# A change to a kernel

A Trainium2 kernel in raw Bass. Each change is traced through the code before it is run; then its result is given, and at the end why.

## The inputs

From the reference program:

~~~python
kernel_name = 'mk_xattn_ffn_d4_seqx_r4_22c72f'
~~~

The reference program's inputs, by name, type and shape:

~~~text
x: float32 [8, 256, 256]
ctx_768: float32 [8, 256, 192]
mask_BxS2_bf1: bool [8, 256]
L0_xattn_Wq: float32 [256, 256]
L0_xattn_Wk: float32 [192, 256]
L0_xattn_Wv: float32 [192, 256]
L0_xattn_Wo: float32 [256, 256]
L0_ffn_Wr: float32 [256, 8]
L0_ffn_W1: float32 [8, 256, 1024]
L0_ffn_W2: float32 [8, 1024, 256]
L1_xattn_Wv: float32 [128, 256]
L1_xattn_bv: float32 [128]
L1_xattn_Wt: float32 [128, 192]
L1_xattn_bt: float32 [128]
L1_ffn_wqkv: float32 [2, 256, 1536]
L1_ffn_q_scale: float32 [2, 64]
L1_ffn_k_scale: float32 [2, 64]
L1_ffn_wo: float32 [2, 512, 256]
L1_ffn_ln_g: float32 [2, 256]
L1_ffn_ln_b: float32 [2, 256]
L1_ffn_w1: float32 [2, 256, 1364]
L1_ffn_b1: float32 [2, 1364]
L1_ffn_w2: float32 [2, 682, 256]
L1_ffn_b2: float32 [2, 256]
L2_xattn_Wq: float32 [256, 256]
L2_xattn_bq: float32 [256]
L2_xattn_Wk: float32 [192, 256]
L2_xattn_bk: float32 [256]
L2_xattn_Wv: float32 [192, 256]
L2_xattn_bv: float32 [256]
L2_xattn_Wo: float32 [256, 256]
L2_xattn_bo: float32 [256]
L2_xattn_scale: float32 [1]
L2_ffn_Wg: float32 [256, 8]
L2_ffn_W1: float32 [8, 256, 1024]
L2_ffn_b1: float32 [8, 1024]
L2_ffn_W2: float32 [8, 1024, 256]
L2_ffn_b2: float32 [8, 256]
L2_ffn_Ws1: float32 [256, 1024]
L2_ffn_bs1: float32 [1024]
L2_ffn_Ws2: float32 [1024, 256]
L2_ffn_bs2: float32 [256]
L3_xattn_Wq: float32 [256, 256]
L3_xattn_Wk: float32 [192, 256]
L3_xattn_Wv: float32 [192, 256]
L3_xattn_Wo: float32 [256, 256]
L3_xattn_bo: float32 [256]
L3_ffn_router_weight: float32 [16, 256]
L3_ffn_router_bias: float32 [16]
L3_ffn_w_gate: float32 [16, 128, 256]
L3_ffn_w_up: float32 [16, 128, 256]
L3_ffn_w_down: float32 [16, 256, 128]
~~~

## The kernel

This version passes the check below. Parts that the changes do not touch are left out, as marked.

~~~python
from contextlib import ExitStack
import numpy as np
import concourse.bass as bass
from concourse import mybir
F32 = mybir.dt.float32
BF16 = mybir.dt.bfloat16
F32R = mybir.dt.float32r
U8, U32, I32 = mybir.dt.uint8, mybir.dt.uint32, mybir.dt.int32
ALU = mybir.AluOpType
ACT = mybir.ActivationFunctionType
AX_X = mybir.AxisListType.X
ds = bass.ds
P = 128
B, S, D = 8, 256, 256
T = B * S
NT = T // P
KD = D // P
DC = 192
KC = [P, DC - P]
GROUP = 512
# ... lines 21 to 24 left out
HEADS, HD, SLOT = 16, 16, 32
# ... lines 26 to 31 left out
DEPTH, LH, LD, WIN = 2, 8, 64, 128
INNER = LH * LD
HID = int(D * 4 * 2 / 3)
HC_FF = -(-HID // P)
HPAD = HC_FF * P
QK_SCALE = 8.0
SIGNALS = """dve_step dve_pair pool_step variance powered normed turned xT_put kept mask_step ctx_staged qk_proj
qk_put v_proj v_put scored max_put max_turned q_topped scored_T exped weighed summed o_normed o_turned o_put y_done
y_added logits logitsT_put shifted chosen counted h_done h_put gated expert_used squared sq_summed rooted z_staged
# ... lines 41 to 47 stand in the diff
upper_max_in lower_max_sent upper_max_sent""".split()
START = 8
class Signal:
    def __init__(self, sem, base):
        self.sem, self.base = sem, base
    def __call__(self, n):
        return self.sem, self.base + n
    def spent(self, n):
        self.base += n
class Steps:
    def __init__(self, count, i=0, per=0):
        self.count, self.at, self.n = count, i * per, 0
# ... lines 60 to 62 left out
    def settle(self, eng):
        eng.wait_ge(*self.count(self.at + self.n))
# ... lines 65 to 69 left out
        self.nc, self.ctx, self.dram, self.counts, self.tensors = nc, ctx, dram, {}, 0
# ... lines 71 to 74 left out
        self.xT = self.sb("xn_T", [P, KD, T])
        self.xn = self.sb("xn_tok", [P, NT, D])
        self.ctxT = self.sb("ctx_T", [P, 2, T])
# ... lines 78 to 83 left out
        self.ps = ctx.enter_context(nc.psum_tensor("ps", [P, 8, 512], F32))
    def sb(self, name, shape, dt=F32, ctx=None):
        self.tensors += 1
        return (ctx or self.ctx).enter_context(self.nc.sbuf_tensor(f"{name}_{self.tensors}", shape, dt))
    def sig(self, name):
        return self.counts[name]
# ... lines 90 to 128 left out
class Moments:
    def __init__(self, c, sb, shape):
        self.nc = c.nc
        self.sum, self.diff, self.square, self.scaled, self.mean, self.total = (
            sb("mo_" + n, shape) for n in ("sum", "diff", "square", "scaled", "mean", "total"))
    def join(self, dve, step, at, means, squares, quarter, mean, total):
        nc, (m0, m1), (q0, q1) = self.nc, means, squares
        diff, scaled, both, square = self.diff[at], self.scaled[at], self.sum[at], self.square[at]
# ... lines 137 to 142 left out
def norm_phase(c, transposed=True, fetch=None):
    nc, ctx = c.nc, ExitStack()
    stepped, variance, powered = c.sig("dve_step"), c.sig("variance"), c.sig("powered")
    normed, turned, put = c.sig("normed"), c.sig("turned"), c.sig("xT_put")
    RING = 4
    count = [0]
    with ctx:
        def sb(name, shape):
            return c.sb("ln_" + name, shape, ctx=ctx)
# ... lines 152 to 155 left out
        def _(dve):
            step = Steps(stepped)
            for lo, hi in NORM_GROUPS:
                st, at = c.stats[:, lo:hi], (slice(None), slice(lo, hi))
# ... lines 160 to 164 left out
            for n, (lo, hi) in enumerate(NORM_GROUPS):
                dve.wait_ge(*powered(n + 1))
                for t in range(lo, hi):
                    nc.vector.tensor_scalar(c.xn[:, t], c.x[:, t], moments.mean[:, t:t + 1], rstd[:, t:t + 1],
                                            ALU.subtract, ALU.mult).then_inc(normed.sem, 1)
# ... lines 170 to 180 left out
        if transposed:
            @block.tensor
            def _(pe):
                for t in range(NT):
                    if t >= RING:
                        pe.wait_ge(*put(t - RING + 1))
                    pe.wait_ge(*normed(t + 1))
# ... lines 188 to 198 left out
    for sgn, n in ((variance, len(NORM_GROUPS)), (powered, len(NORM_GROUPS)), (normed, NT)):
# ... lines 200 to 203 left out
def shifted_norm_phase(c, z, zstats, w_in, affine, fetch):
    nc, ctx = c.nc, ExitStack()
    stepped, halves, shifted = c.sig("dve_step"), c.sig("halves_joined"), c.sig("halves_shifted")
    variance, powered = c.sig("variance"), c.sig("powered")
    raised, raised_put, first_set, first_made = c.sig("stats_raised"), c.sig("raised_put"), c.sig("first_set"), c.sig(
        "first_made")
    normed, turned, put = c.sig("normed"), c.sig("turned"), c.sig("xT_put")
    RING, H = 4, D // 2
    S_BANK, R_BANK, F_BANK = 5, 6, 5
    count = [0]
    with ctx:
        def sb(name, shape):
            return c.sb("sn_" + name, shape, ctx=ctx)
# ... lines 217 to 222 left out
        def _(dve):
# ... lines 224 to 230 left out
            at = (slice(None), slice(None))
# ... lines 232 to 237 left out
            for n, (lo, hi) in enumerate(NORM_GROUPS):
# ... lines 239 to 242 left out
                for t in range(lo, hi):
                    nc.vector.tensor_scalar(zn[:, t, 0:H], z[:, t, 0:H], mr[:, 0, t:t + 1], mr[:, 1, t:t + 1],
                                            ALU.subtract, ALU.mult)
                    nc.vector.tensor_scalar(zn[:, t, H:D], z[:, t, H:D], up[:, 0, t:t + 1], up[:, 1, t:t + 1],
                                            ALU.subtract, ALU.mult).then_inc(normed.sem, 1)
# ... lines 248 to 261 left out
        def _(pe):
# ... lines 263 to 278 left out
            for t in range(NT):
                if t >= RING:
                    pe.wait_ge(*put(t - RING + 1))
                pe.wait_ge(*normed(t + 1))
# ... lines 283 to 287 left out
            nc.tensor.matmul(c.ps[:, F_BANK, 0:B], c.ones[0:1, :], first[:], start=True, stop=True
                             ).then_inc(first_made.sem, 1)
        @block.scalar
        def _(act):
# ... lines 292 to 294 left out
            for t in range(NT):
# ... lines 296 to 298 left out
                put_half(c.xT[:, 1, t * P + 1:t * P + 1 + n], c.ps[:, t % RING, P:P + n], 1).then_inc(put.sem, 1)
            act.wait_ge(*first_made(1))
            put_half(c.xT[:, 1].rearrange("p (b s) -> p b s", s=S)[:, :, 0], c.ps[:, F_BANK, 0:B], 1)
    stepped.spent(count[0])
    for sgn, n in ((halves, 1), (shifted, 1), (variance, len(NORM_GROUPS)), (powered, len(NORM_GROUPS)),
                   (raised, len(NORM_GROUPS)), (raised_put, len(NORM_GROUPS)), (normed, NT), (turned, NT), (put, NT),
                   (first_set, 1), (first_made, 1)):
        sgn.spent(n)
def xattn_phase(c, tag, masked=False, scale=0.25, biased=False, scale_in=False):
    nc, ctx, dram = c.nc, ExitStack(), c.dram
# ... lines 309 to 312 left out
    (loaded, mstep, k_proj, k_put, k_rest, q_proj, q_put, q_rest, stepped, variance, powered, normed, turned, x_put, v_proj, v_put, scored, max_put, max_turned, topped, scored_T, exped, weighed, o_put, o_turned, inverted, o_normed, on_turned, on_put, y_done, y_added, bias_added) = (
        c.sig(n) for n in names)
# ... lines 315 to 318 left out
    max_in = [c.sig("lower_max_in"), c.sig("upper_max_in")]
    PAIRS, HALF, CH, HPCH, SLOTS = HEADS // 2, HEADS // 2, 4, 4, 8
    K_BUFS, Q_BUFS, STEPS = 4, 3, HEADS // 2
# ... lines 322 to 327 stand in the diff
    ROWS_S = ROWS_M + 1
    K_LOADS = 6 + 2 * masked
# ... lines 330 to 336 stand in the diff
        khl, qhl = sb("khl", [P, 2, KD, S], F32R), sb("qhl", [P, 2, KD, S], F32R)
        ks, qs = sb("ks", [P, K_BUFS, PAIRS, S], F32R), sb("qs", [P, Q_BUFS, PAIRS, S], F32R)
        xs = sb("row", [P, 4, D])
        rstd, var = sb("rstd", [P, NT]), sb("var", [P, NT])
        moments = Moments(c, sb, [P, NT])
        mean = moments.mean
# ... lines 343 to 349 stand in the diff
        ctx_in = [c.sig("first_context_in"), c.sig("context_in")]
# ... lines 351 to 357 stand in the diff
        S_BANK, M_BANK, O_BANK, Y_BANK, W_BANK = 0, 3, 5, 6, 7
        @block.gpsimd
        def _(pool):
            if masked:
# ... lines 362 to 365 left out
            if masked:
                pool.wait_ge(*mask_in(16))
                nc.gpsimd.tensor_scalar(mask[:], mask8[0:1], -1.0, HUGE, ALU.add, ALU.mult).then_inc(rows_masked.sem, 1)
                pool.wait_ge(*rows_masked(1))
                pool.wait_ge(*any_key(1))
# ... lines 371 to 386 stand in the diff
            if masked:
# ... lines 388 to 394 stand in the diff
                sp.dma_start(c.ctxT[:, :, lo:hi], dram["ctxT"][:, :, lo:hi]).then_inc(ctx_in[0].sem, 16)
# ... lines 396 to 409 stand in the diff
                sp.wait_ge(*k_rest(b + 1))
                sp.dma_start(dram["x_keys"][b].rearrange("(a p) t -> p a t", p=P),
# ... lines 412 to 416 left out
            def stack_keys(b):
# ... lines 418 to 421 left out
                for j in range(2):
                    for n, part in enumerate((0, 0, 1)):
                        at = 64 * j + HD * n
                        sp.dma_start(ks[at:at + HD, b % K_BUFS].bitcast(F32), parts[part, j]
                                     ).then_inc(k_in[b % 3].sem, 16)
                    if masked:
                        at = 64 * j + 3 * HD
# ... lines 429 to 431 left out
            def stack_queries(b):
# ... lines 433 to 436 left out
                for j in range(2):
                    for n, part in enumerate((0, 1, 0)):
                        at = 64 * j + HD * n
                        sp.dma_start(qs[at:at + HD, b % Q_BUFS].bitcast(F32), parts[part, j]
                                     ).then_inc(q_in[b % 2].sem, 16)
            send_keys(0)
            send_queries(0)
            if masked:
# ... lines 445 to 451 stand in the diff
            send_keys(1)
            send_queries(1)
# ... lines 454 to 457 left out
            if masked:
# ... lines 459 to 471 left out
        def _(pe):
            def turn_rows(b):
                if masked and b == 0:
                    pe.wait_ge(*ident_in(16))
                pe.wait_ge(*normed(b + 1))
                if b < 3:
# ... lines 478 to 483 stand in the diff
                                                  xs[:, 2 * (b % 2) + t, k * P:(k + 1) * P], c.ident[:])
                ins.then_inc(turned.sem, 1)
            def project_keys(b):
# ... lines 487 to 516 stand in the diff
                ins = nc.tensor.matmul(c.ps[:, M_BANK + h % 2, qt * S:(qt + 1) * S],
                                       qs[r:r + ROWS_M, b % Q_BUFS, n, qt * P:(qt + 1) * P],
                                       ks[r:r + ROWS_M, b % K_BUFS, n], start=True, stop=True)
                if qt:
                    ins.then_inc(scored.sem, 1)
            def score_T(b, n, h, kt):
                r = 64 * (h % 2)
                ins = nc.tensor.matmul(c.ps[:, S_BANK + (HEADS * b + n) % 3, kt * S:(kt + 1) * S],
# ... lines 525 to 553 left out
            def weigh(b, ch):
                pe.wait_ge(*exped(HEADS * b + HPCH * (ch + 1)))
                pe.wait_ge(*o_put(CH * b + ch))
# ... lines 557 to 565 left out
            def turn_out(b, qt):
                pe.wait_ge(*o_put(CH * b + CH))
# ... lines 568 to 571 left out
                for ch in range(CH):
                    ins = nc.tensor.transpose(c.ps[:, Y_BANK, ch * P:(ch + 1) * P],
                                              ot[:, b % 2, ch, qt * P:(qt + 1) * P], c.ident[:])
                ins.then_inc(o_turned.sem, 1)
            def turn_back(b):
                pe.wait_ge(*o_normed(2 * b + 2))
                pe.wait_ge(*topped(min(2 * b + 5, 2 * B)))
                for k in range(KD):
                    for qt in range(2):
                        ins = nc.tensor.transpose(c.ps[:, Y_BANK, k * S + qt * P:k * S + (qt + 1) * P],
# ... lines 582 to 599 stand in the diff
            project_queries(1)
            pe.wait_ge(*rows_set(16 * 2 * (1 + masked)))
# ... lines 602 to 608 stand in the diff
                elif k == 5:
                    project_keys(2)
                elif k == 7:
# ... lines 612 to 645 left out
            weigh(B - 1, CH - 1)
# ... lines 647 to 649 left out
            output(B - 1)
        @block.scalar
        def _(act):
# ... lines 653 to 659 stand in the diff
                if masked:
                    ins = nc.scalar.activation(khl[:, 0], bank, ACT.Identity, scale=anyk[:, b:b + 1])
                else:
                    ins = nc.scalar.copy(khl[:, 0], bank)
                ins.then_inc(k_put.sem, 1)
            def lead_queries(b):
                act.wait_ge(*q_proj(b + 1))
# ... lines 667 to 673 left out
            def put_values(b):
                act.wait_ge(*v_proj(b + 1))
                act.wait_ge(*weighed(CH * (b - 1)))
                nc.scalar.copy(va[:, b % 2, :, :, 0:HD],
                               c.ps[:, W_BANK].rearrange("p (k h d) -> p k h d", k=2, h=HEADS)).then_inc(v_put.sem, 1)
            def put_maxima(b, half):
                act.wait_ge(*max_turned(2 * b + half + 1))
                act.wait_ge(*max_in[half](32 * b))
                nc.scalar.copy(mxT[0:HALF, half], c.ps[0:HALF, Y_BANK, 0:S]).then_inc(topped.sem, 1)
# ... lines 683 to 686 left out
            def top_queries(b, half):
                act.wait_ge(*max_sent[half](16 * b + 16))
                for j in range(2):
                    at = 64 * j + MAX_AT
                    act.dma_start(qs[at:at + 1, b % Q_BUFS, 4 * half:4 * half + 4].bitcast(F32),
                                  dram["x_maxima"][b:b + 1, half, 4 * j:4 * j + 4]).then_inc(max_in[half].sem, 16)
            def weights(b, n):
                h = n ^ 1
                act.wait_ge(*scored_T(HEADS * b + n + 1))
                act.wait_ge(*weighed(CH * b + h // HPCH - 1))
                nc.scalar.activation(pT[:, h % SLOTS].rearrange("p k q -> p (k q)"),
                                     c.ps[:, S_BANK + (HEADS * b + n) % 3], ACT.Exp).then_inc(exped.sem, 1)
            def put_o(b, ch):
                act.wait_ge(*weighed(CH * b + ch + 1))
                if ch == 0:
                    act.wait_ge(*o_turned(2 * b - 2))
                nc.scalar.copy(ot[:, b % 2, ch], c.ps[:, O_BANK, 0:S]).then_inc(o_put.sem, 1)
# ... lines 704 to 710 stand in the diff
                at = 64 * j + MAX_AT
                act.dma_start(ks[at:at + 1].bitcast(F32).rearrange("p n g s -> p (n g) s"),
                              consts[:, 0:1].to_broadcast([1, K_BUFS * PAIRS, S])).then_inc(rows_set.sem, 16)
# ... lines 714 to 719 stand in the diff
            lead_keys(0)
            put_rows(0)
            lead_queries(0)
# ... lines 723 to 767 left out
        def _(dve):
            bank = c.ps[:, W_BANK].rearrange("p (c t) -> p c t", c=KD)
            chain = Steps(stepped)
            def find_moments(n):
# ... lines 772 to 777 left out
                st, at = c.stats[:, lo:hi], (slice(None), slice(lo, hi))
# ... lines 779 to 783 left out
            def normalise_rows(b):
                dve.wait_ge(*powered(1 if 2 * b < GROUPS[0][1] else 2))
                dve.wait_ge(*turned(b - 1))
                for t in range(2):
                    n = 2 * b + t
                    ins = nc.vector.tensor_scalar(xs[:, 2 * (b % 2) + t], c.x[:, n], mean[:, n:n + 1],
                                                  rstd[:, n:n + 1], ALU.subtract, ALU.mult)
                ins.then_inc(normed.sem, 1)
            if masked:
# ... lines 793 to 807 stand in the diff
                    ins = nc.vector.scalar_tensor_tensor(khl[:, 1], bank, anyk[:, b:b + 1], khl[:, 0].bitcast(F32),
                                                         ALU.mult, ALU.subtract)
                else:
                    ins = nc.vector.tensor_tensor(khl[:, 1], bank, khl[:, 0].bitcast(F32), ALU.subtract)
# ... lines 812 to 829 left out
            def normalise_out(b, qt):
                dve.wait_ge(*o_turned(2 * b + qt + 1))
# ... lines 832 to 834 left out
                nc.vector.reciprocal(rec[:, qt], heads[:, :, HD]).then_inc(inverted.sem, 1)
                dve.wait_ge(*inverted(2 * b + qt + 1))
# ... lines 837 to 839 left out
            def add(b):
                dve.wait_ge(*y_done(b + 1))
                if biased:
                    dve.wait_ge(*bias_added(b + 1))
                xb = c.x[:, 2 * b:2 * b + 2].rearrange("p t d -> p (t d)")
                nc.vector.tensor_tensor(xb, xb, c.ps[:, Y_BANK], ALU.add).then_inc(y_added.sem, 1)
            def measure(b):
                dve.wait_ge(*y_added(b + 1))
                for t in range(2):
# ... lines 849 to 858 stand in the diff
                maximum(0, h)
                if h == 11:
# ... lines 861 to 870 stand in the diff
                    elif k == 2 and b:
                        normalise_out(b - 1, 0)
                    elif k == 3:
# ... lines 874 to 877 left out
                    elif k == 5 and b + 3 < B:
                        normalise_rows(b + 3)
                    elif k == 6 and b:
                        add(b - 1)
                    elif k == 7 and b:
# ... lines 883 to 888 stand in the diff
    rows_set.spent(16 * 2 * (1 + masked))
    consts_set.spent(1)
    stepped.spent(count[0])
# ... lines 892 to 897 stand in the diff
    if masked:
        any_key.spent(1)
        rows_masked.spent(2)
        for sgn in (mask_in, ident_in, *ctx_in, *x_in):
            sgn.spent(16)
    if biased:
        bias_added.spent(B)
    for sgn in (k_sent, q_sent):
# ... lines 906 to 912 left out
    for sgn, n in ((k_proj, 1), (k_put, 1), (k_rest, 1), (q_proj, 1), (q_put, 1), (q_rest, 1),
                   (normed, 1), (turned, 1), (x_put, 1), (v_proj, 1), (v_put, 1), (scored, HEADS),
                   (max_put, HEADS), (max_turned, 2), (topped, 2), (scored_T, HEADS), (exped, HEADS), (weighed, CH),
                   (o_put, CH), (o_turned, 2), (inverted, 2), (o_normed, 2), (on_turned, 1), (on_put, 1), (y_done, 1),
                   (y_added, 1)):
# ... lines 918 to 937 left out
        ins = nc.tensor.transpose(c.ps[:, lg_bank, t * n:(t + 1) * n], lgT[0:n, t * P:(t + 1) * P],
                                  c.ident[0:n, 0:n])
    ins.then_inc(made.sem, 1)
def softmax_router(c, tag, top, weights, slots, rows_back, firsts, passed=None, shared=None):
    nc, ctx = c.nc, ExitStack()
    loaded, made, copied, step_s = c.sig("weights_in"), c.sig("logits"), c.sig("logitsT_put"), c.sig("dve_step")
    shifted, exped, chosen, counted = c.sig("shifted"), c.sig("exped"), c.sig("chosen"), c.sig("counted")
    with ctx:
        def sb(name, shape):
            return c.sb("ro_" + name, shape, F32, ctx)
# ... lines 948 to 952 left out
        before, run = sb("before", [P, 2, NT, E]), sb("run", [P, NT, E])
# ... lines 954 to 981 left out
        def _(act):
            for g in range(NG):
                act.wait_ge(*made(g + 1))
                nc.scalar.copy(lgT[0:E, g * GROUP:(g + 1) * GROUP], c.ps[0:E, g % 2, :]).then_inc(copied.sem, 1)
# ... lines 986 to 1066 left out
    for sgn in (shifted, exped, chosen, counted):
# ... lines 1068 to 1071 left out
    nc, ctx = c.nc, ExitStack()
# ... lines 1073 to 1192 left out
    def spent(self):
        self.w_in.spent(64)
        self.h_done.spent(FC * NG)
        self.h_put.spent(FC * NG)
        self.y_done.spent(TPG * NG)
        self.y_added.spent(TPG * NG)
def expert_phases(c, tag):
    nc, ctx, first = c.nc, ExitStack(), tag == "L0f_"
# ... lines 1201 to 1207 left out
    with ctx:
# ... lines 1209 to 1233 left out
        def experts(eng, body, after=None, pairs=(0, E // 2)):
# ... lines 1235 to 1243 left out
        def for_spare_tiles(eng, signals):
            used = eng.value_load(firsts[0:1, E:E + 1], min_val=0, max_val=tiles)
            with eng.Fori(used, tiles):
                for sgn, n in signals:
                    eng.wait_ge(*sgn(used * n))
                    eng.sem_inc(sgn.sem, n)
# ... lines 1250 to 1338 left out
def route_groups(dve, nc, step, q, between):
# ... lines 1340 to 1372 left out
    HALF = NT // 2
    shape = [P, HALF, n, n]
    for half in range(2):
        at = slice(half * HALF, (half + 1) * HALF)
# ... lines 1377 to 1395 left out
        def sb(name, shape):
            return c.sb("gr_" + name, shape, F32, ctx)
# ... lines 1398 to 1404 left out
def grouped_layer(c):
    nc, ctx = c.nc, ExitStack()
    loaded, made, copied, step_s = c.sig("weights_in"), c.sig("logits"), c.sig("logitsT_put"), c.sig("dve_step")
# ... lines 1408 to 1412 left out
    UP = KD * I3
# ... lines 1414 to 1416 left out
    with ctx:
        q = GroupedRouter(c, ctx)
        xh, xl = (c.sb("ge_" + n, [P, KD, T], F32R, ctx) for n in ("xh", "xl"))
# ... lines 1420 to 1422 left out
        hh, hl = (c.sb("ge_" + n, [P, 2, GROUP], F32R, ctx) for n in ("hh", "hl"))
# ... lines 1424 to 1457 left out
        def _(pe):
            def rise(e, par, g):
# ... lines 1460 to 1465 left out
                for m in range(2):
                    for a, (wp, xp) in enumerate(((wh, xh), (wh, xl), (wl, xh))):
                        for k in range(KD):
                            at = m * UP + k * I3
# ... lines 1470 to 1491 left out
        def _(act):
# ... lines 1493 to 1495 left out
            def copy_logits(g):
                act.wait_ge(*made(g + 1))
                nc.scalar.copy(q.lgT[0:E3, g * GROUP:(g + 1) * GROUP], c.ps[0:E3, g % 2, :]).then_inc(copied.sem, 1)
            def lead(e, par, pair):
# ... lines 1500 to 1502 left out
                nc.scalar.copy(wh[:, par], w[:, par]).then_inc(w_lead.sem, 1)
# ... lines 1504 to 1508 left out
            def put_aside(n):
                e, g = n // NG, n % NG
                for tt in range(TPG):
                    act.wait_ge(*y_done(TPG * n + tt + 1))
                    nc.scalar.copy(park[e][:, g * TPG + tt], c.ps[:, 4 + tt, 0:D]).then_inc(y_added.sem, 1)
            def expert(e, par, more, parks):
                for g in range(NG):
# ... lines 1516 to 1521 left out
                    nc.scalar.copy(hh[:, g % 2], h[:, g % 2]).then_inc(h_lead.sem, 1)
# ... lines 1523 to 1538 left out
        def _(pool):
# ... lines 1540 to 1544 left out
            def rest(e, par):
# ... lines 1546 to 1612 left out
    for sgn in w_in:
        sgn.spent(16 * E3 // 2)
    for sgn in (w_lead, w_rest):
        sgn.spent(E3)
    for sgn in (h_done, gated, h_put, h_lead, h_rest):
# ... lines 1618 to 1620 left out
def similarity_phase(c):
    nc, ctx = c.nc, ExitStack()
    loaded, staged, projected, put = c.sig("weights_in"), c.sig("ctx_staged"), c.sig("qk_proj"), c.sig("qk_put")
    squared, summed, rooted = c.sig("squared"), c.sig("sq_summed"), c.sig("rooted")
    dotted, added, step_s = c.sig("y_done"), c.sig("y_added"), c.sig("dve_step")
    with ctx:
        def sb(name, shape):
            return c.sb("si_" + name, shape, F32, ctx)
# ... lines 1629 to 1639 left out
        def _(pe):
            pe.wait_ge(*loaded(32))
            with pe.Fori(0, H) as i:
                for s in range(2):
                    bank = c.ps[:, s, :]
# ... lines 1645 to 1669 left out
        def _(act):
            act.wait_ge(*loaded(32))
            with act.Fori(0, H) as i:
                for s in range(2):
                    act.wait_ge(*projected(2 * i + s + 1))
                    for side in range(2):
                        part = c.ps[:, s, side * S:(side + 1) * S]
# ... lines 1677 to 1700 left out
    for sgn in (projected, squared, summed, rooted, dotted, added):
        sgn.spent(B)
def local_projections(c, d, z, qT, kT, v, t1, t2, wqkv, w_in, fetch):
    nc, ctx, dram = c.nc, ExitStack(), c.dram
# ... lines 1705 to 1708 left out
    HC = INNER // P
    HALF = LD // 2
    with ctx:
        def sb(name, shape):
            return c.sb("lp_" + name, shape, F32, ctx)
# ... lines 1714 to 1805 left out
        def _(act):
            def put_rows(i):
# ... lines 1808 to 1810 left out
                nc.scalar.copy(hs[:, 1, 1:S], c.ps[:, 6, S:2 * S - 1]).then_inc(h_put.sem, 1)
            def take(i, tt, between=None):
# ... lines 1813 to 1818 left out
                nc.scalar.copy(v[:, ds(2 * i + tt, 1)].squeeze(1), c.ps[:, 3 * tt + 2, :]).then_inc(v_put.sem, 1)
# ... lines 1820 to 1841 left out
        def _(dve):
# ... lines 1843 to 1854 left out
            with dve.Fori(0, B) as i:
                step = Steps(step_s, i, 4)
                for tt in range(2):
# ... lines 1858 to 1864 left out
                    nc.vector.tensor_tensor(
                        t1[:, tt].rearrange("p a (h d) -> p (a h) d", d=LD),
                        c.ps[:, 3 * tt:3 * tt + 2, :].rearrange("p a (h d) -> p (a h) d", d=LD),
                        rn[:, tt].unsqueeze(2).to_broadcast([P, 2 * LH, LD]), ALU.mult).then_inc(lengthed.sem, 1)
# ... lines 1869 to 1876 left out
    for sgn, n in ((z_staged, 1), (h_turned, 1), (h_put, 1), (qkv_done, 2), (squared, 2), (v_put, 2), (summed, 2),
                   (rooted, 2), (lengthed, 2), (q_rot, 2), (k_rot, 2), (qk_turned, 4), (qk_put, 4)):
        sgn.spent(B * n)
def local_weighing(c, d, z, zstats, qT, kT, v, wo, mask, w, w_in):
    nc, ctx, dram = c.nc, ExitStack(), c.dram
# ... lines 1882 to 1885 left out
    HC = INNER // P
    AHEAD = 4
    with ctx:
        def sb(name, shape, dt=F32):
            return c.sb("lw_" + name, shape, dt, ctx)
# ... lines 1891 to 1894 left out
        rec, ot = sb("rec", [P, LH, 2]), sb("ot", [P, HC, S])
# ... lines 1896 to 1918 left out
        def _(pe):
            pe.wait_ge(*pair_s(2))
            def score(i, h):
# ... lines 1922 to 1924 left out
                bank = c.ps[:, 1 + h % AHEAD, :]
# ... lines 1926 to 2067 left out
    for sgn, n in ((q_staged, HC), (v_staged, 1), (scored, LH), (topped, LH), (negated, LH), (exped, LH),
                   (inverted, LH), (p_normed, LH), (p_turned, LH), (p_put, LH), (weighed, LH // 2), (o_put, 2),
                   (y_done, 1), (added, 2)):
        sgn.spent(B * n)
def local_attention(c, d, z, zstats, w, w_in):
    with ExitStack() as ctx:
        qT, kT = (c.sb("la_" + n, [P, INNER // P, T], ctx=ctx) for n in ("qT", "kT"))
        v = c.sb("la_v", [P, NT, INNER], ctx=ctx)
        wo, mask = c.sb("la_wo", [P, INNER // P, D], ctx=ctx), c.sb("la_mask", [P, 3 * WIN], ctx=ctx)
# ... lines 2077 to 2083 left out
def local_ff(c, d, z, zstats, w1, w1_in, last):
    nc, ctx, dram = c.nc, ExitStack(), c.dram
    loaded, affine_in, joined = c.sig("weights_in"), c.sig("affine_in"), c.sig("x_joined")
    h_done, gated, h_put = c.sig("h_done"), c.sig("gated"), c.sig("h_put")
    y_done, added = c.sig("y_done"), c.sig("y_added")
    with ctx:
        def sb(name, shape):
            return c.sb("lf_" + name, shape, F32, ctx)
# ... lines 2092 to 2101 left out
        (xh, xl), (w1h, w1l), (w2h, w2l), (hh, hl) = (
            [c.sb(f"lf_{n}_{part}", shape, F32R, ctx) for part in ("lead", "less")] for n, shape in (
                ("x", [P, KD, T]), ("w1", [P, KD, 2 * HPAD]), ("w2", [P, NH, D]), ("h", [P, NH + 1, GROUP])))
        x_lead, x_rest, w_lead, w_rest, h_lead, h_rest = (c.sig(n) for n in (
# ... lines 2106 to 2118 left out
        def _(pe):
            def rise(g, s, f):
# ... lines 2121 to 2124 left out
                for side in range(2):
                    for a, (wp, xp) in enumerate(((w1h, xh), (w1h, xl), (w1l, xh))):
                        for k in range(KD):
                            at = side * HPAD + f * P
# ... lines 2129 to 2231 left out
    for sgn in (x_lead, x_rest):
        sgn.spent(NG)
    for sgn in (w_lead, w_rest):
        sgn.spent(NH + 1)
    for sgn in (h_done, gated, h_put, h_lead, h_rest):
# ... lines 2237 to 2290 left out
def _rope():
# ... lines 2292 to 2296 left out
    scale = base[None] ** ((t - S // 2) / f4(WIN // 2))[:, None]
# ... lines 2298 to 2350 left out
    arrays, dram = {}, {}
    for name, a in _layouts(inputs).items():
        arrays[f"in_{name}_dram"] = a
        dram[name] = nc.dram_tensor(f"in_{name}_dram", a.shape, _mybir.dt.from_np(a.dtype), kind="ExternalInput").ap()
# ... lines 2355 to 2357 left out
        dram[name] = nc.dram_tensor(name, (rows, D), _mybir.dt.float32, kind="Internal").ap()
    for name in ("x_keys", "x_queries"):
        dram[name] = nc.dram_tensor(name, (B, 2 * D, S), _mybir.dt.float32, kind="Internal").ap()
# ... lines 2361 to 2364 left out
~~~

## The check

Each version is built for the chip and then run in the instruction-level simulator with its race detector on. The run must end, and the outputs must be finite and agree with the reference within bounds. A version can fail by a data race, a semaphore race, a deadlock, NaN or inf, wrong values, a read of memory that it has not written, or a refusal by the build. The simulator fills memory that was never written with NaN and refuses most reads of bytes that still belong to an earlier tile.

## Change 1, to the kernel above

~~~diff
--- before.py
+++ after.py
@@ -41,7 +41,7 @@
 h_turned qkv_done lengthed q_rotated k_rotated qk_turned max_negated p_turned p_put inverted set_up
 q_rest_put k_rest_put spread y_put q_staged v_staged p_normed x_lead_put
 x_rest_put w_lead_put w_rest_put h_lead_put h_rest_put k_proj k_put q_proj q_put consts_set any_key mask_rows_set wq_scaled on_turned on_put bias_added halves_joined halves_shifted stats_raised raised_put first_set
-first_made x_joined""".split()
+first_made x_joined ctx_lead_put ctx_rest_put on_rest_put kq_lead_put kq_rest_put vo_lead_put vo_rest_put""".split()
 DMA_SIGNALS = """loaded weights_in even_expert_in odd_expert_in shifted_in stored shared_in
 rows_sent scratch_zeroed even_part_in odd_part_in tile_stored quarter0_back quarter1_back quarter2_back
 quarter3_back output_weights_in local_weights_in affine_in keys_sent queries_sent rows_set key_weights_in query_weights_in mask_in first_context_in context_in first_x_in x_in ident_in first_keys_in second_keys_in third_keys_in even_queries_in odd_queries_in lower_max_in
@@ -322,6 +322,11 @@
     GROUPS = ((0, 4), (4, NT))
     CTX_PARTS = ((0, 2 * S), (2 * S, T))
     consts_set = c.sig("consts_set")
+    ctx_lead, ctx_rest, on_rest, x_rest = (c.sig(n) for n in ("ctx_lead_put", "ctx_rest_put", "on_rest_put",
+                                                              "x_rest_put"))
+    kq_lead, kq_rest, vo_lead, vo_rest = (c.sig(n) for n in ("kq_lead_put", "kq_rest_put", "vo_lead_put",
+                                                             "vo_rest_put"))
+    CTX_BUFS = 3
     count = [0]
     ROWS_M = 3 * HD + masked
     MAX_AT = ROWS_M
@@ -330,7 +335,12 @@
     with ctx:
         def sb(name, shape, dt=F32):
             return c.sb("xa_" + name, shape, dt, ctx)
-        wq, wk, wv, wo = (sb(n, [P, KD, D]) for n in ("wq", "wk", "wv", "wo"))
+        raw = c.xT[:, 0].rearrange("p (n k d) -> p n k d", n=4, k=KD)
+        wq, wk, wv, wo = (raw[:, n] for n in range(4))
+        (wqh, wql), (wkh, wkl), (wvh, wvl), (woh, wol) = (
+            [sb(n + m, [P, KD, D], F32R) for m in "hl"] for n in ("wq", "wk", "wv", "wo"))
+        ch_, cl_ = (sb("ctx" + m, [P, CTX_BUFS, KD, S], F32R) for m in "hl")
+        xh, xl = (sb("x" + m, [P, KD, S], F32R) for m in "hl")
         qcol = sb("qcol", [P, KD]) if scale_in else None
         qscale = sb("qscale", [P, 1]) if scale_in else None
         bo = sb("bo", [P, 1, D]) if biased else None
@@ -343,7 +353,8 @@
         consts, warm = sb("consts", [1, 2, S]), sb("warm", [1, 1])
         va = sb("v", [P, 2, 2, HEADS, SLOT])
         mx, mxT = sb("mx", [P, 2, 2, P]), sb("mxT", [P, 2, S], F32R)
-        ot, on, onT = sb("ot", [P, 2, CH, S]), sb("on", [P, 2, D]), sb("onT", [P, KD, S])
+        ot, on = sb("ot", [P, 2, CH, S]), sb("on", [P, 2, D])
+        onh, onl = (sb("on" + m, [P, KD, S], F32R) for m in "hl")
         rec = sb("rec", [P, 2, HEADS])
         pT = c.xn[:].rearrange("p a d -> p (a d)").rearrange("p (h k q) -> p h k q", h=SLOTS, k=2)
         kw_in, qw_in, mask_in, ident_in = (c.sig(n) for n in ("key_weights_in", "query_weights_in", "mask_in", "ident_in"))
@@ -351,7 +362,7 @@
         x_in, any_key, rows_masked, scaled = [c.sig("first_x_in"), c.sig("x_in")], c.sig("any_key"), c.sig(
             "mask_rows_set"), c.sig("wq_scaled")
         if masked:
-            mask8, mask = sb("mask8", [P, T], U8), sb("mask", [1, T])
+            mask8, mask = sb("mask8", [P, T], U8), c.xT[0:1, 1]
             anyk, mbias = sb("anyk", [P, B]), sb("mbias", [1, T], F32R)
         n_loads, n_query_loads, SCALES = 2 + biased, 1 + 2 * scale_in, 1 + scale_in
         block = ctx.enter_context(nc.Block(no_gpsimd_drain=True))
@@ -371,16 +382,42 @@
                 nc.gpsimd.tensor_tensor(
                     mbias[:].rearrange("p (b s) -> p b s", b=B), mask[:].rearrange("p (b s) -> p b s", b=B),
                     anyk[0:1].unsqueeze(2).to_broadcast([1, B, S]), ALU.mult).then_inc(rows_masked.sem, 1)
-            for n, (lo, hi) in enumerate(GROUPS):
+            def raise_variance(n):
+                lo, hi = GROUPS[n]
                 pool.wait_ge(*variance(n + 1))
                 nc.gpsimd.tensor_tensor(rstd[:, lo:hi], var[:, lo:hi], c.half[:, 1, lo:hi], ALU.pow
                                         ).then_inc(powered.sem, 1)
+            def split_ctx(b):
+                if masked and b == 2:
+                    pool.wait_ge(*ctx_in[1](16))
+                if b >= CTX_BUFS:
+                    pool.wait_ge(*v_proj(b - CTX_BUFS + 1))
+                at, part = b % CTX_BUFS, c.ctxT[:, :, b * S:(b + 1) * S]
+                nc.gpsimd.tensor_copy(ch_[:, at], part).then_inc(ctx_lead.sem, 1)
+                pool.wait_ge(*ctx_lead(b + 1))
+                nc.gpsimd.tensor_tensor(cl_[:, at], part, ch_[:, at].bitcast(F32), ALU.subtract
+                                        ).then_inc(ctx_rest.sem, 1)
+            raise_variance(0)
+            pool.wait_ge(*ctx_rest(1))
+            split_ctx(1)
+            raise_variance(1)
+            pool.wait_ge(*loaded(16 * n_loads))
+            for n, (w, lead, rest) in enumerate(((wv, wvh, wvl), (wo, woh, wol))):
+                nc.gpsimd.tensor_copy(lead[:], w).then_inc(vo_lead.sem, 1)
+                pool.wait_ge(*vo_lead(n + 1))
+                nc.gpsimd.tensor_tensor(rest[:], w, lead[:].bitcast(F32), ALU.subtract).then_inc(vo_rest.sem, 1)
+            def add_bias(b):
+                pool.wait_ge(*normed(b + 1))
+                xb = c.x[:, 2 * b:2 * b + 2]
+                nc.gpsimd.tensor_tensor(xb, xb, bo[:].to_broadcast([P, 2, D]), ALU.add).then_inc(bias_added.sem, 1)
+            for b in range(2, B + 2):
+                if b < B:
+                    split_ctx(b)
+                if biased:
+                    add_bias(b - 2)
+            pool.wait_ge(*ctx_rest(B))
+            pool.wait_ge(*vo_rest(2))
             if biased:
-                pool.wait_ge(*loaded(16 * n_loads))
-                for b in range(B):
-                    pool.wait_ge(*normed(b + 1))
-                    xb = c.x[:, 2 * b:2 * b + 2]
-                    nc.gpsimd.tensor_tensor(xb, xb, bo[:].to_broadcast([P, 2, D]), ALU.add).then_inc(bias_added.sem, 1)
                 pool.wait_ge(*bias_added(B))
             pool.wait_ge(*powered(len(GROUPS)))
             pool.wait_ge(*mstep(1))
@@ -388,7 +425,7 @@
                 pool.wait_ge(*rows_masked(2))
         @block.sync
         def _(sp):
-            sp.dma_start(wk[:], dram[tag + "wk"]).then_inc(kw_in.sem, 16)
+            sp.dma_start(wk, dram[tag + "wk"]).then_inc(kw_in.sem, 16)
             if masked:
                 sp.dma_start(mask8[:], dram["mask"].partition_broadcast(P)).then_inc(mask_in.sem, 16)
                 lo, hi = CTX_PARTS[0]
@@ -396,14 +433,14 @@
                 lo, hi = GROUPS[0]
                 sp.dma_start(c.x[:, lo:hi], dram["x"][:, lo:hi]).then_inc(x_in[0].sem, 16)
                 sp.dma_start(c.eye[:], dram["ident"]).then_inc(ident_in.sem, 16)
-            sp.dma_start(wq[:], dram[tag + "wq"]).then_inc(qw_in.sem, 16)
+            sp.dma_start(wq, dram[tag + "wq"]).then_inc(qw_in.sem, 16)
             if scale_in:
                 sp.dma_start(qcol[:], dram[tag + "qcol"]).then_inc(qw_in.sem, 16)
                 sp.dma_start(qscale[:], dram[tag + "scale"].partition_broadcast(P)).then_inc(qw_in.sem, 16)
             if masked:
                 lo, hi = GROUPS[1]
                 sp.dma_start(c.x[:, lo:hi], dram["x"][:, lo:hi]).then_inc(x_in[1].sem, 16)
-            sp.dma_start(wv[:], dram[tag + "wv"]).then_inc(loaded.sem, 16)
+            sp.dma_start(wv, dram[tag + "wv"]).then_inc(loaded.sem, 16)
             if biased:
                 sp.dma_start(bo[:], dram[tag + "bo"].partition_broadcast(P)).then_inc(loaded.sem, 16)
             def send_keys(b):
@@ -445,7 +482,7 @@
                 sp.wait_ge(*rows_masked(2))
             stack_keys(0)
             stack_queries(0)
-            sp.dma_start(wo[:], dram[tag + "wo"]).then_inc(loaded.sem, 16)
+            sp.dma_start(wo, dram[tag + "wo"]).then_inc(loaded.sem, 16)
             if masked:
                 lo, hi = CTX_PARTS[1]
                 sp.dma_start(c.ctxT[:, :, lo:hi], dram["ctxT"][:, :, lo:hi]).then_inc(ctx_in[1].sem, 16)
@@ -478,6 +515,7 @@
                     pe.wait_ge(*k_rest(b + 1))
                 else:
                     pe.wait_ge(*v_put(b - 1))
+                    pe.wait_ge(*x_rest(b))
                 for k in range(KD):
                     for t in range(2):
                         ins = nc.tensor.transpose(c.ps[:, W_BANK, k * S + t * P:k * S + (t + 1) * P],
@@ -487,30 +525,39 @@
                 pe.wait_ge(*q_rest(b))
                 if b == 2:
                     pe.wait_ge(*v_put(1))
-                    if masked:
-                        pe.wait_ge(*ctx_in[1](16))
+                pe.wait_ge(*ctx_rest(b + 1))
+                if b == 0:
+                    pe.wait_ge(*kq_rest(1))
                 for ch in range(KD):
-                    for k in range(KD):
-                        ins = nc.tensor.matmul(c.ps[:, W_BANK, ch * S:(ch + 1) * S], wk[:, k, ch * P:(ch + 1) * P],
-                                               c.ctxT[:, k, b * S:(b + 1) * S], start=(k == 0), stop=(k == KD - 1))
+                    for a, (w, s) in enumerate(((wkh, ch_), (wkl, ch_), (wkh, cl_))):
+                        for k in range(KD):
+                            ins = nc.tensor.matmul(c.ps[:, W_BANK, ch * S:(ch + 1) * S], w[:, k, ch * P:(ch + 1) * P],
+                                                   s[:, b % CTX_BUFS, k], start=(a == 0 and k == 0),
+                                                   stop=(a == 2 and k == KD - 1))
                 ins.then_inc(k_proj.sem, 1)
             def project_queries(b):
-                pe.wait_ge(*x_put(b + 1))
+                pe.wait_ge(*x_rest(b + 1))
+                if b == 0:
+                    pe.wait_ge(*kq_rest(2))
                 for ch in range(KD):
-                    for k in range(KD):
-                        ins = nc.tensor.matmul(c.ps[:, W_BANK, ch * S:(ch + 1) * S], wq[:, k, ch * P:(ch + 1) * P],
-                                               c.xT[:, k, b * S:(b + 1) * S], start=(k == 0), stop=(k == KD - 1))
+                    for a, (w, s) in enumerate(((wqh, xh), (wql, xh), (wqh, xl))):
+                        for k in range(KD):
+                            ins = nc.tensor.matmul(c.ps[:, W_BANK, ch * S:(ch + 1) * S], w[:, k, ch * P:(ch + 1) * P],
+                                                   s[:, k], start=(a == 0 and k == 0), stop=(a == 2 and k == KD - 1))
                 ins.then_inc(q_proj.sem, 1)
             def project_values(b):
                 if b:
                     pe.wait_ge(*k_rest(min(b + 3, B)))
                 pe.wait_ge(*q_rest(min(b + 2, B)))
                 pe.wait_ge(*v_put(b))
+                if b == 0:
+                    pe.wait_ge(*vo_rest(1))
                 for kt in range(2):
-                    at = b * S + kt * P
-                    for k in range(KD):
-                        ins = nc.tensor.matmul(c.ps[:, W_BANK, kt * D:(kt + 1) * D], c.ctxT[:, k, at:at + P],
-                                               wv[:, k], start=(k == 0), stop=(k == KD - 1))
+                    for a, (s, w) in enumerate(((ch_, wvh), (cl_, wvh), (ch_, wvl))):
+                        for k in range(KD):
+                            ins = nc.tensor.matmul(c.ps[:, W_BANK, kt * D:(kt + 1) * D],
+                                                   s[:, b % CTX_BUFS, k, kt * P:(kt + 1) * P], w[:, k],
+                                                   start=(a == 0 and k == 0), stop=(a == 2 and k == KD - 1))
                 ins.then_inc(v_proj.sem, 1)
             def score(b, h, qt):
                 r, n = 64 * (h % 2), h // 2
@@ -582,18 +629,17 @@
                                                   on[:, qt, k * P:(k + 1) * P], c.ident[:])
                 ins.then_inc(on_turned.sem, 1)
             def output(b):
-                pe.wait_ge(*on_put(b + 1))
+                pe.wait_ge(*on_rest(b + 1))
+                if b == 0:
+                    pe.wait_ge(*vo_rest(2))
                 for qt in range(2):
-                    for k in range(KD):
-                        ins = nc.tensor.matmul(c.ps[:, Y_BANK, qt * D:(qt + 1) * D], onT[:, k, qt * P:(qt + 1) * P],
-                                               wo[:, k], start=(k == 0), stop=(k == KD - 1))
+                    for a, (s, w) in enumerate(((onh, woh), (onh, wol), (onl, woh))):
+                        for k in range(KD):
+                            ins = nc.tensor.matmul(c.ps[:, Y_BANK, qt * D:(qt + 1) * D], s[:, k, qt * P:(qt + 1) * P],
+                                                   w[:, k], start=(a == 0 and k == 0), stop=(a == 2 and k == KD - 1))
                 ins.then_inc(y_done.sem, 1)
-            pe.wait_ge(*kw_in(16))
-            if masked:
-                pe.wait_ge(*ctx_in[0](16))
             project_keys(0)
             turn_rows(0)
-            pe.wait_ge(*scaled(SCALES))
             project_queries(0)
             project_keys(1)
             turn_rows(1)
@@ -602,7 +648,6 @@
             for k in range(STEPS):
                 step(-1, k)
                 if k == 2:
-                    pe.wait_ge(*loaded(16 * n_loads))
                     project_values(0)
                 elif k == 4:
                     turn_maxima(0, 0)
@@ -653,7 +698,8 @@
             bank = c.ps[:, W_BANK].rearrange("p (c t) -> p c t", c=KD)
             def put_rows(b):
                 act.wait_ge(*turned(b + 1))
-                nc.scalar.copy(c.xT[:, :, b * S:(b + 1) * S], bank).then_inc(x_put.sem, 1)
+                act.wait_ge(*q_proj(b))
+                nc.scalar.copy(xh[:], bank).then_inc(x_put.sem, 1)
             def lead_keys(b):
                 act.wait_ge(*k_proj(b + 1))
                 act.wait_ge(*k_sent(16 * b))
@@ -704,7 +750,7 @@
             def put_back(b):
                 act.wait_ge(*on_turned(b + 1))
                 act.wait_ge(*y_done(b))
-                nc.scalar.copy(onT[:].rearrange("p k q -> p (k q)"), c.ps[:, Y_BANK]).then_inc(on_put.sem, 1)
+                nc.scalar.copy(onh[:].rearrange("p k q -> p (k q)"), c.ps[:, Y_BANK]).then_inc(on_put.sem, 1)
             nc.scalar.activation(warm[:], c.ones[0:1, 0:1], ACT.Exp)
             act.wait_ge(*consts_set(1))
             for j in range(2):
@@ -714,6 +760,13 @@
                 if masked:
                     act.dma_start(qs[at - 1:at].bitcast(F32).rearrange("p n g s -> p (n g) s"),
                                   consts[:, 1:2].to_broadcast([1, Q_BUFS * PAIRS, S])).then_inc(rows_set.sem, 16)
+            if masked:
+                act.wait_ge(*ctx_in[0](16))
+            nc.scalar.copy(ch_[:, 0], c.ctxT[:, :, 0:S]).then_inc(ctx_lead.sem, 1)
+            act.wait_ge(*kw_in(16))
+            nc.scalar.copy(wkh[:], wk).then_inc(kq_lead.sem, 1)
+            act.wait_ge(*scaled(SCALES))
+            nc.scalar.copy(wqh[:], wq).then_inc(kq_lead.sem, 1)
             act.wait_ge(*mstep(1))
             if masked:
                 act.wait_ge(*any_key(1))
@@ -793,15 +846,31 @@
                 dve.wait_ge(*mask_in(16))
                 nc.vector.tensor_reduce(anyk[:], mask8[:].rearrange("p (b s) -> p b s", b=B), AX_X, ALU.max
                                         ).then_inc(any_key.sem, 1)
+            def rest_first(n):
+                if n == 0:
+                    dve.wait_ge(*ctx_lead(1))
+                    nc.vector.tensor_tensor(cl_[:, 0], c.ctxT[:, :, 0:S], ch_[:, 0].bitcast(F32), ALU.subtract
+                                            ).then_inc(ctx_rest.sem, 1)
+                dve.wait_ge(*kq_lead(n + 1))
+                w, lead, rest = ((wk, wkh, wkl), (wq, wqh, wql))[n]
+                nc.vector.tensor_tensor(rest[:], w, lead[:].bitcast(F32), ALU.subtract).then_inc(kq_rest.sem, 1)
+            def rest_rows(b):
+                dve.wait_ge(*x_put(b + 1))
+                nc.vector.tensor_tensor(xl[:], bank, xh[:].bitcast(F32), ALU.subtract).then_inc(x_rest.sem, 1)
+            def rest_back(b):
+                dve.wait_ge(*on_put(b + 1))
+                nc.vector.tensor_tensor(onl[:].rearrange("p k q -> p (k q)"), c.ps[:, Y_BANK],
+                                        onh[:].rearrange("p k q -> p (k q)").bitcast(F32), ALU.subtract
+                                        ).then_inc(on_rest.sem, 1)
             dve.wait_ge(*mstep(1))
             find_moments(0)
             def scale_queries():
                 dve.wait_ge(*qw_in(16 * n_query_loads))
                 if scale_in:
                     nc.vector.tensor_scalar(qcol[:], qcol[:], qscale[:, 0:1], None, ALU.mult).then_inc(scaled.sem, 1)
-                    nc.vector.tensor_scalar(wq[:], wq[:], qscale[:, 0:1], None, ALU.mult).then_inc(scaled.sem, 1)
+                    nc.vector.tensor_scalar(wq, wq, qscale[:, 0:1], None, ALU.mult).then_inc(scaled.sem, 1)
                 else:
-                    nc.vector.tensor_scalar(wq[:], wq[:], scale, None, ALU.mult).then_inc(scaled.sem, 1)
+                    nc.vector.tensor_scalar(wq, wq, scale, None, ALU.mult).then_inc(scaled.sem, 1)
             def rest_keys(b):
                 dve.wait_ge(*k_put(b + 1))
                 if masked:
@@ -849,10 +918,14 @@
                     tile_stats(c, 2 * b + t)
             normalise_rows(0)
             scale_queries()
+            rest_first(0)
+            rest_first(1)
             rest_keys(0)
+            rest_rows(0)
             normalise_rows(1)
             rest_queries(0)
             rest_keys(1)
+            rest_rows(1)
             rest_queries(1)
             find_moments(1)
             for h in range(HEADS):
@@ -861,10 +934,17 @@
                     normalise_rows(2)
                 elif h == 13:
                     rest_keys(2)
+                elif h == 15:
+                    rest_rows(2)
             for b in range(B):
                 for k in range(STEPS):
                     if b + 1 < B:
                         maximum(b + 1, 2 * k)
+                    if k == 6 and b:
+                        rest_back(b - 1)
+                    elif k == 0 and 0 < b < B - 2:
+                        rest_rows(b + 2)
+                    if b + 1 < B:
                         maximum(b + 1, 2 * k + 1)
                     if k == 1 and b + 2 < B:
                         rest_queries(b + 2)
@@ -883,6 +963,7 @@
                         measure(b - 1)
             normalise_out(B - 1, 0)
             normalise_out(B - 1, 1)
+            rest_back(B - 1)
             add(B - 1)
             measure(B - 1)
     loaded.spent(16 * n_loads)
@@ -892,6 +973,10 @@
     for sgn in (variance, powered):
         sgn.spent(len(GROUPS))
     mstep.spent(1)
+    for sgn in (kq_lead, kq_rest, vo_lead, vo_rest):
+        sgn.spent(2)
+    for sgn in (ctx_lead, ctx_rest, on_rest, x_rest):
+        sgn.spent(B)
     scaled.spent(SCALES)
     kw_in.spent(16)
     qw_in.spent(16 * n_query_loads)
~~~

### Trace

1. Diff inventory, in order.
 - Seven new signals; `x_rest_put` was already declared.
 - `wq, wk, wv, wo` become views of `c.xT[:, 0]`, `mask` of `c.xT[0:1, 1]`.
 - New F32R pairs: four weights, `ch_/cl_` (3 slots), `xh/xl`, `onh/onl`; `onT` goes.
 - Pool: `raise_variance`, `split_ctx`, the wv/wo split, interleaved bias adds.
 - SP: destinations only.
 - PE: three-term products in W_BANK and Y_BANK. Waits on `kw_in`, `ctx_in`, `scaled`, `loaded` are removed; waits on `ctx_rest`, `kq_rest`, `x_rest`, `vo_rest`, `on_rest` are added.
 - ACT: `put_rows` and `put_back` write `xh`/`onh`; three first copies.
 - DVE: `rest_first`, `rest_rows`, `rest_back`.
 - New `spent` lines.

2. Aliases. T = 2048 and n·k·d = 4·2·256 = 2048, so `raw` fits and `raw[:, n]` is [P, 2, 256]. `mask` lies in the other half of `xT`. Does the phase still write `xT`? Its only printed writer, `put_rows`, now targets `xh`, and the only printed reader, `project_queries`, now reads `xh, xl`. The overlap question closes there.

3. Space per partition, in bytes. Added: weights 8·2048 = 16384, ctx 2·6144 = 12288, `xh/xl` 4096, `onh/onl` 4096; sum 36864. Removed: weights 8192, `onT` 2048, masked `mask` 8192.
 Phase buffers otherwise:
 - `khl/qhl` 8192, `ks` 32768, `qs` 24576, `xs` 4096, `va` 8192
 - `mx` 2048, `mxT` 2048, `ot` 8192, `on` 2048, `consts` 2048, `mask8` 2048, `mbias` 8192
 - sum 104448.
 Four 16384 persistent tensors (`x` is sized by its use) make 65536. The total is 206848, plus about 700 of small phase tensors. Against about 212992 (the Trainium skill gives roughly 208 KiB usable on its SBUF page), about 5.4 KB remains for eye, ones, half, stats and any other persistent tensors, and possibly `bo` (1024). Those declarations are left out, so the fit is probable and not proven.

4. Who waits for the loaded weights now? ACT waits `kw_in(16)` before `wkh`, and DVE's rest reads `wk` after `kq_lead(1)`. DVE waits `qw_in`, scales `wq`, increments `scaled`; ACT waits `scaled(SCALES)`, copies, and `kq_lead(2)` gates DVE's rest. PE waits `kq_rest(1)` and `kq_rest(2)`. Pool waits `loaded(16 * n_loads)` before splitting wv and wo, and PE waits `vo_rest(1)`/`vo_rest(2)`. Each removed wait has a successor.

5. Start-up cycle? DVE: moments(0), then rows(0) needing `powered(1)`. Pool supplies that in `raise_variance(0)` before it blocks on `ctx_rest(1)`. DVE then scales, which frees ACT's wait on `scaled`; ACT had already incremented `ctx_lead`. `rest_first(0)` raises `ctx_rest` to 1, so Pool splits slot 1 and raises it to 2. PE `project_keys(1)` needs exactly 2. Pool next wants `variance(2)`, from moments(1) after `rest_queries(1)`; PE reaches `project_queries(1)` without Pool's later work. `wo` is issued by SP after the stacks of batch 0, which need no later Pool work. This start drains.

6. Shared semaphores. `ctx_lead` is raised by ACT once, then by Pool. Could Pool's increment meet DVE's `ctx_lead(1)`? Pool first waits `ctx_rest(1)`, which follows DVE's wait. `ctx_rest` passes from DVE to Pool through the same line, so values name single increments.

7. Context ring. `split_ctx(3)` waits `v_proj(1)` and refills slot 0, last read by `project_values(0)`; `split_ctx(7)` waits `v_proj(5)`, slot 1, last read by batch 4. The Trainium skill states that matmuls complete in program order, so earlier key products are done too. Reverse direction: `project_keys(3)` needs `ctx_rest(4)`, hence values(0), issued at k == 2 before keys(2). Generally values(b) waits `k_rest(min(b + 3, B))`, so keys(b+2) precedes values(b) and needs only values(b-1). There is no cycle. Masked `split_ctx(2)` waits `ctx_in[1](16)`; part 0 covers columns 0 to 511, batches 0 and 1.

8. W_BANK and `xh/xl`. `turn_rows(0)`, ACT `x_put(1)`, DVE `rest_rows(0)` waiting `x_put(1)`, then `project_queries(0)` waiting `x_rest(1)`: one engine at a time on the bank. `put_rows(b)` waits `q_proj(b)`, protecting `xh`, and `xl` inherits that through `x_put`. For b = 3 the turn waits `v_put(2)` and `x_rest(3)`.

9. Does every `rest_rows` occur? Indices 0, 1, 2 come in the prologue; the loop guard `0 < b < B - 2` gives b = 1..5, rows 3..7. That is eight, matching `x_rest.spent(B)`.

10. DVE order. `rest_rows(2)` follows `maximum(0,15)`; its turn waits `k_rest(3)` from h == 13. At b = 1, k = 0, `rest_rows(3)` sits after `maximum(2,0)`. `turn_rows(3)` needs `v_put(2)`, values(1), keys(3), all of iteration 0; `rest_queries(3)` at k == 1 follows. ACT's placement of `put_rows` and PE's placement of the turns are left out.

11. `rest_back(b-1)` stands between maxima 12 and 13 at k == 6. If PE issued `turn_back` only after a score that needs maximum 13, this would lock. PE's loop is left out. `turn_back(b)` waits `topped(min(2 * b + 5, 2 * B))`, which for batch b-1 is only the first-half maxima of batch b+1, and `o_normed` comes from earlier DVE trips; so the printed waits permit it before head 13 is reduced. `output` waits `on_rest`, and `add` comes later in the same trip. No printed line forms the cycle.

12. Y_BANK: ACT copies `onh`, DVE subtracts after `on_put(b + 1)`, PE overwrites after `on_rest(b + 1)`. `put_back` waits `y_done(b)`, so `onh` is free; `onl` follows. The last batch has `rest_back(B - 1)` before `add(B - 1)`.

13. Legality and values. Pool touches only SBUF. The DVE subtractions have one PSUM input. F32R tiles are written by copies and subtractions, read back by `bitcast(F32)`. Each output is 256 columns, two regions per bank, each group finished before the next starts. hi·hi + lo·hi + hi·lo drops only the lo·lo term.

14. Bias. `add_bias(b - 2)` for b = 2..9 covers 0..7, each after `normed(b + 1)` of its own batch; `add` waits `bias_added(b + 1)`. `split_ctx` ahead of it needs only earlier values. Order holds.

15. Weighing: no fault follows from the printed lines. The riskiest new access is the `ch_` slot refill, closed by `pool.wait_ge(*v_proj(b - CTX_BUFS + 1))`. Residual risks are the tight SBUF total and DVE waits against hidden PE and ACT order. The forecast is a pass.

Verdict before the run: it passes the check (chance of passing: 76 in 100).

### Result

The version passed the check. It also gave the right result on a Trainium2 chip.

## Why change 1 passed

A near version deadlocked:

~~~text
DeadlockException: Deadlock detected!
simulate(): machine quiescent with 14 timeline(s) still parked — deadlock:
  Core 0: DVE waits for PL, PL waits for PE, PE waits for DVE.
  The program has branches, so an instruction said to be still to come may never run.
  Core 0: DVE is stuck at I-13791 (TensorTensor, kernel.py:911): bias_added (Sem175) is 8 and must be >= 9. PL I-10856 (TensorTensor, kernel.py:417) would add 1, but comes 5 instructions after I-10846, where PL is stuck; 15 more instructions would add to it.
  Core 0: PL is stuck at I-10846 (Tenso
~~~

From that version to this one:

~~~diff
--- before.py
+++ after.py
@@ -407,13 +407,16 @@
                 pool.wait_ge(*vo_lead(n + 1))
                 nc.gpsimd.tensor_tensor(rest[:], w, lead[:].bitcast(F32), ALU.subtract).then_inc(vo_rest.sem, 1)
-            for b in range(2, B):
-                split_ctx(b)
+            def add_bias(b):
+                pool.wait_ge(*normed(b + 1))
+                xb = c.x[:, 2 * b:2 * b + 2]
+                nc.gpsimd.tensor_tensor(xb, xb, bo[:].to_broadcast([P, 2, D]), ALU.add).then_inc(bias_added.sem, 1)
+            for b in range(2, B + 2):
+                if b < B:
+                    split_ctx(b)
+                if biased:
+                    add_bias(b - 2)
             pool.wait_ge(*ctx_rest(B))
             pool.wait_ge(*vo_rest(2))
             if biased:
-                for b in range(B):
-                    pool.wait_ge(*normed(b + 1))
-                    xb = c.x[:, 2 * b:2 * b + 2]
-                    nc.gpsimd.tensor_tensor(xb, xb, bo[:].to_broadcast([P, 2, D]), ALU.add).then_inc(bias_added.sem, 1)
                 pool.wait_ge(*bias_added(B))
             pool.wait_ge(*powered(len(GROUPS)))
~~~

The place most likely to break was Pool's single in-order stream, which now carries both the context splits and the bias adds.

In the near version `for b in range(2, B): split_ctx(b)` ran in full before any bias add. From `split_ctx(3)` on, each split first waits at `pool.wait_ge(*v_proj(b - CTX_BUFS + 1))`, and later splits need later value products. On DVE, `add(b)` holds at `dve.wait_ge(*bias_added(b + 1))`, which Pool would raise only after the last split. PE in turn needs DVE's later maxima and remainders. The message shows this ring: DVE waits for PL, PL for PE, PE for DVE, with `bias_added` at 8 needing 9. The 8 is either a starting value (`START = 8` is printed, but the lines that would apply it are left out) or the eight adds of an earlier biased phase; either way the wait for 9 is that of `add(0)`, on this phase's first bias add. The message is cut before Pool's semaphore.

Here the loop `for b in range(2, B + 2)` issues `add_bias(b - 2)` after each split. `add_bias(0)` follows `split_ctx(2)`, which has no `v_proj` wait, and `add_bias(1)` follows `split_ctx(3)`, which needs only `v_proj(1)`. The eight adds cover batches 0 to 7, each still gated by `normed(b + 1)`. The rule comes from the code and the message: an engine stopped at a wait issues nothing behind it.

The trace in hindsight. The forecast was right. Step 14 decided it: "split_ctx ahead of it needs only earlier values" is the property the near version lacked, though the step did not draw the ring through DVE's `add`. Step 7's recount holds: `split_ctx(3)` needs `v_proj(1)` and `split_ctx(7)` needs `v_proj(5)`. Step 3's listed sums, 36864, 104448 and 206848, recompute. One clause of step 13 is too wide: "The DVE subtractions have one PSUM input" holds for `rest_rows` and `rest_back`, while those in `rest_first` read only SBUF; the limit of one PSUM input is kept either way. 

Steps 3, 10 and 11 rested partly on left-out lines: the remaining declarations, and PE's and ACT's loop order. The pass settles that the build found space and that the hidden order does not lock in the simulator; the chip run gave the right result too.

To carry over. When work that waits on a consumer's progress is added to an in-order engine stream, check whether increments queued behind it are needed, through other engines, for that same progress; interleave per batch rather than running one whole loop first.
